# Attention softmax pipeline: the probability-transpose PSUM bank T split into alternating halves, a looser PE wait, and an earlier score-minimum step in the first half-group

A Trainium2 kernel in raw Bass, reviewed for correctness before it was run.

## The reference

~~~python
import numpy as np
import jax
import jax.numpy as jnp
def _softmax(x, axis=-1):
    return jax.nn.softmax(x, axis=axis)
def _gelu(x):
    return jax.nn.gelu(x, approximate=True)
def _silu(x):
    return jax.nn.silu(x)
def _sigmoid(x):
    return jax.nn.sigmoid(x)
def _layernorm(x, axis=-1, eps=1e-05):
    m = jnp.mean(x, axis=axis, keepdims=True)
    v = jnp.var(x, axis=axis, keepdims=True)
    return (x - m) / jnp.sqrt(v + eps)
def _scatter_add(tgt, idx, src, axis=0):
    return tgt.at[idx].add(src)
def _segment_sum(src, seg, n):
    return jax.ops.segment_sum(src, seg, n)
kernel_name = 'mk_macaron_d1_jaxref_r8_b2c473'
def setup_inputs(seed: int=0):
    np.random.seed(seed)
    _w = jnp.asarray
    def _L0_attn_setup():
        import jax, jax.numpy as jnp
        import numpy as np
        HIDDEN = 512
        HEAD_DIM = 128
        N_Q_HEADS = 32
        N_KV_HEADS = 8
        SLIDING_WINDOW = 128
        ROPE_THETA = 10000.0
        BATCH, SEQ = (1, 256)
        def _rope(t, pos):
            d = t.shape[-1]
            half = d // 2
            inv_freq = ROPE_THETA ** (-jnp.arange(half, dtype=jnp.float32) / half)
            ang = pos[:, None].astype(jnp.float32) * inv_freq[None, :]
            cos = jnp.cos(ang)[None, :, None, :]
            sin = jnp.sin(ang)[None, :, None, :]
            t1, t2 = (t[..., :half], t[..., half:])
            return jnp.concatenate([t1 * cos - t2 * sin, t1 * sin + t2 * cos], axis=-1)
        key = jax.random.key(seed)
        ks = jax.random.split(key, 5)
        w_scale = HIDDEN ** (-0.5)
        return {'x': jax.random.normal(ks[0], (BATCH, SEQ, HIDDEN), jnp.float32), 'wq': jax.random.normal(ks[1], (HIDDEN, N_Q_HEADS * HEAD_DIM), jnp.float32) * w_scale, 'wk': jax.random.normal(ks[2], (HIDDEN, N_KV_HEADS * HEAD_DIM), jnp.float32) * w_scale, 'wv': jax.random.normal(ks[3], (HIDDEN, N_KV_HEADS * HEAD_DIM), jnp.float32) * w_scale, 'wo': jax.random.normal(ks[4], (N_Q_HEADS * HEAD_DIM, HIDDEN), jnp.float32) * w_scale}
    _L0_attn_in = _L0_attn_setup()
    def _L0_ffn_setup():
        import jax, jax.numpy as jnp
        import numpy as np
        B, S, D, O, E, R = (2, 512, 512, 512, 8, 16)
        TOP_K = 2
        SCALING = 32.0 / 16.0
        key = jax.random.key(seed)
        k = jax.random.split(key, 6)
        x = jax.random.normal(k[0], (B, S, D), dtype=jnp.float32)
        W_base = jax.random.normal(k[1], (O, D), dtype=jnp.float32) * 0.02
        b_base = jax.random.normal(k[2], (O,), dtype=jnp.float32) * 0.02
        W_router = jax.random.normal(k[3], (E, D), dtype=jnp.float32) * 0.01
        lora_A = jax.random.normal(k[4], (E, R, D), dtype=jnp.float32) * (1.0 / np.sqrt(D))
        lora_B = jax.random.normal(k[5], (E, O, R), dtype=jnp.float32) * 0.02
        return {'x': x, 'W_base': W_base, 'b_base': b_base, 'W_router': W_router, 'lora_A': lora_A, 'lora_B': lora_B}
    _L0_ffn_in = _L0_ffn_setup()
    _d = {'L0_attn_x': _L0_attn_in['x'], 'L0_attn_wq': _L0_attn_in['wq'], 'L0_attn_wk': _L0_attn_in['wk'], 'L0_attn_wv': _L0_attn_in['wv'], 'L0_attn_wo': _L0_attn_in['wo'], 'L0_ffn_W_base': _L0_ffn_in['W_base'], 'L0_ffn_b_base': _L0_ffn_in['b_base'], 'L0_ffn_W_router': _L0_ffn_in['W_router'], 'L0_ffn_lora_A': _L0_ffn_in['lora_A'], 'L0_ffn_lora_B': _L0_ffn_in['lora_B']}
    _x0 = _d['L0_attn_x']
    _d['L0_attn_x'] = jax.random.normal(jax.random.fold_in(jax.random.key(seed), 1), (4, 256, 512), dtype=_x0.dtype)
    del _x0
    return _d
def reference(L0_attn_x, L0_attn_wq, L0_attn_wk, L0_attn_wv, L0_attn_wo, L0_ffn_W_base, L0_ffn_b_base, L0_ffn_W_router, L0_ffn_lora_A, L0_ffn_lora_B):
    def _L0_attn_ref(x, wq, wk, wv, wo):
        import jax, jax.numpy as jnp
        import numpy as np
        HIDDEN = 512
        HEAD_DIM = 128
        N_Q_HEADS = 32
        N_KV_HEADS = 8
        SLIDING_WINDOW = 128
        ROPE_THETA = 10000.0
        BATCH, SEQ = (1, 256)
        def _rope(t, pos):
            d = t.shape[-1]
            half = d // 2
            inv_freq = ROPE_THETA ** (-jnp.arange(half, dtype=jnp.float32) / half)
            ang = pos[:, None].astype(jnp.float32) * inv_freq[None, :]
            cos = jnp.cos(ang)[None, :, None, :]
            sin = jnp.sin(ang)[None, :, None, :]
            t1, t2 = (t[..., :half], t[..., half:])
            return jnp.concatenate([t1 * cos - t2 * sin, t1 * sin + t2 * cos], axis=-1)
        B, S, _ = x.shape
        G = N_Q_HEADS // N_KV_HEADS
        sm_scale = HEAD_DIM ** (-0.5)
        q = (x @ wq).reshape(B, S, N_Q_HEADS, HEAD_DIM)
        k = (x @ wk).reshape(B, S, N_KV_HEADS, HEAD_DIM)
        v = (x @ wv).reshape(B, S, N_KV_HEADS, HEAD_DIM)
        pos = jnp.arange(S)
        q = _rope(q, pos)
        k = _rope(k, pos)
        qg = q.reshape(B, S, N_KV_HEADS, G, HEAD_DIM)
        scores = jnp.einsum('bqhgd,bshd->bhgqs', qg, k) * sm_scale
        i = pos[:, None]
        j = pos[None, :]
        allowed = (j <= i) & (j > i - SLIDING_WINDOW)
        neg = jnp.finfo(scores.dtype).min
        scores = jnp.where(allowed[None, None, None], scores, neg)
        attn = jax.nn.softmax(scores, axis=-1)
        out = jnp.einsum('bhgqs,bshd->bqhgd', attn, v).reshape(B, S, N_Q_HEADS * HEAD_DIM)
        return out @ wo
    def _L0_ffn_ref(x, W_base, b_base, W_router, lora_A, lora_B):
        import jax, jax.numpy as jnp
        import numpy as np
        B, S, D, O, E, R = (2, 512, 512, 512, 8, 16)
        TOP_K = 2
        SCALING = 32.0 / 16.0
        d = x.shape[-1]
        n_experts = W_router.shape[0]
        xf = x.reshape(-1, d)
        logits = xf @ W_router.T
        probs = jax.nn.softmax(logits, axis=-1)
        topk_p, topk_i = jax.lax.top_k(probs, TOP_K)
        topk_p = topk_p / jnp.sum(topk_p, axis=-1, keepdims=True)
        w = jnp.sum(jax.nn.one_hot(topk_i, n_experts, dtype=xf.dtype) * topk_p[..., None], axis=1)
        h = jnp.einsum('td,erd->ter', xf, lora_A)
        lora_out = jnp.einsum('ter,eor,te->to', h, lora_B, w) * SCALING
        base = x @ W_base.T + b_base
        return base + lora_out.reshape(x.shape[:-1] + (W_base.shape[0],))
    x = L0_attn_x
    x = x + 0.5 * _L0_ffn_ref(_layernorm(x, axis=-1), L0_ffn_W_base, L0_ffn_b_base, L0_ffn_W_router, L0_ffn_lora_A, L0_ffn_lora_B)
    x = x + _L0_attn_ref(_layernorm(x, axis=-1), L0_attn_wq, L0_attn_wk, L0_attn_wv, L0_attn_wo)
    x = x + 0.5 * _L0_ffn_ref(_layernorm(x, axis=-1), L0_ffn_W_base, L0_ffn_b_base, L0_ffn_W_router, L0_ffn_lora_A, L0_ffn_lora_B)
    return x
_drawn_inputs = setup_inputs
def setup_inputs(seed=0):
    import zlib
    import numpy as np
    out = dict(_drawn_inputs(seed))
    spreads = {}
    factors = {}
    for name, (base, spread) in spreads.items():
        noise = np.random.default_rng([zlib.crc32(name.encode()), seed]).standard_normal(out[name].shape)
        drawn = base * np.exp(spread * noise) if base else spread * noise
        out[name] = jnp.asarray(drawn.astype(out[name].dtype))
    for name, factor in factors.items():
        out[name] = (out[name] * factor).astype(out[name].dtype)
    return out
~~~

## The kernel before

This version passed the check below.

Parts that the change does not touch are left out, as marked.

~~~python
from contextlib import ExitStack
import numpy as np
import concourse.bass as bass
import concourse.mybir as mybir
from concourse.alu_op_type import AluOpType as ALU
F32 = mybir.dt.float32
F32R = mybir.dt.float32r
I32 = mybir.dt.int32
ACT = mybir.ActivationFunctionType
P = 128
BATCH, SEQ, HID = 4, 256, 512
TOK = BATCH * SEQ
NT = TOK // P
KT = HID // P
HEADS, KV, DH = 32, 8, 128
G = HEADS // KV
WINDOW = 128
EXPERTS, RANK, OUT = 8, 16, 512
ER = EXPERTS * RANK
ARW = ER + EXPERTS
EPS = 1e-5
SCALE = DH ** -0.5
THETA = 10000.0
HALF = 512
HT = HALF // P
FAR = 3.0e38
FMAX = 3.4e38
RSQRT_MAGIC = 1597463007.0
NEWTON = 3
WARM = 7
RING = 5
SLOTS = 8
CHUNKS = (9,) * SLOTS
FIRST_HALF = (12, 12, 12, 12, 6, 6, 6, 6)
LAST_HALVES = ((8, 7, 8, 7, 8, 7, 8, 7), (6, 6, 0, 0, 0, 0, 0, 0))
def spread(first, last, hf):
    before = sum(LAST_HALVES[0]) if last and hf else 0
    chunks = LAST_HALVES[hf] if last else FIRST_HALF if first and hf == 0 else CHUNKS
    return [before + sum(chunks[:s]) for s in range(SLOTS + 1)]
def ended(first, last, hf, s):
    if s < 0:
        return ended(first, last, 0, SLOTS - 1) if hf else None
    pos = spread(first, last, hf)
    return next((m for m in range(6) if pos[s] < 12 * (m + 1) <= pos[s + 1]), None)
def v_slot(last, hf):
    return 2 if last and hf else 0
def target(g, last, hf):
    return 2 * g + 1 if last else 2 * g + hf + 1
PASSES = ((0, 0), (0, 1), (1, 0))
assert WINDOW == P and SEQ == 2 * P and OUT == HID and G * DH == HID
def constants():
    ident = np.eye(P, dtype=np.float32)
    i, j = np.arange(P)[:, None], np.arange(P)[None, :]
    causal, past = j <= i, j > i
# ... lines 55 to 63 left out
    rope = np.stack([cos, sin, neg * cos, neg * sin], axis=1).astype(np.float32)
    return ident, mask, np.ascontiguousarray(side), np.ascontiguousarray(rope)
def macaron(nc, x_in, wq, wk, wv, wo, w_base, b_base, w_router, lora_a, lora_b, ident_in, mask_in, side_in, rope_in, out):
    ctx = ExitStack()
    with ctx:
        def sb(name, shape, dt=F32):
            return ctx.enter_context(nc.sbuf_tensor(name, shape, dt))
        def sem(name):
            return ctx.enter_context(nc.semaphore(name))
        x = sb("x", [P, NT, HID])
        xnT = [sb(f"xnT_{s}", [P, KT, TOK], F32R) for s in ("hi", "lo")]
        ident = sb("ident", [P, P])
        mask = sb("mask", [P, 3 * P])
        rope = sb("rope", [P, 4, SEQ])
# ... lines 78 to 92 left out
        sm = sb("sm", [P, 2, 3 * P])
        prob = sb("prob", [P, 2, 3 * P])
        pT_both = sb("pT_hi_lo", [P, 2, 3, G, P], F32R)
        pT = [pT_both[:, s, :, :, :] for s in range(2)]
        oT = [sb(f"oT_{s}", [P, 2, 2, G, P], F32R) for s in ("hi", "lo")]
        nmax = sb("nmax", [P, 2, 2])
# ... lines 99 to 101 left out
        stats = sb("stats", [P, NT, 6])
        mv = sb("mv", [P, NT, 2])
        var = sb("var", [P, NT])
        rstd = sb("rstd", [P, NT])
        nt1 = sb("nt1", [P, NT])
        nt2 = sb("nt2", [P, NT])
        shift = sb("shift", [P, NT])
        top = sb("top", [P, 2, 8])
        ar_part = sb("ar_part", [P, 2, ARW])
        logits = sb("logits", [P, 2, EXPERTS])
        esub = sb("esub", [P, 2, 8])
        ebuf = sb("ebuf", [P, 2, 2, 16])
        etop = sb("etop", [P, 2, 8])
        two = sb("two", [P, 2, 8])
        rest = sb("rest", [P, 2, 16])
        esum = sb("esum", [P, 2])
        einv = sb("einv", [P, 2])
        wgt = sb("wgt", [P, 2, 8])
        ones_b = prob[:, :, :].rearrange("p a c -> p (a c)")
        b_stage = [ones_b[r:r + 1, 0:OUT] for r in (0, 32)]
        bias_rows = pT_both[:, 0, 0, :, :].rearrange("p h n -> p (h n)")
        one_rows = pT_both[:, 1, 0, 0, :]
        wb = [q[s][:, 0, :, :] for s in range(2)]
        wb_keep = [nc.dram_tensor(f"wb_keep_{s}", [P, KT, OUT], F32, kind="Internal").ap() for s in ("hi", "lo")]
        bank = [ctx.enter_context(nc.psum_tensor(f"bank{i}", [P, 512], F32)) for i in range(8)]
        A, S, T, O, C = bank[0:2], bank[2:4], bank[4], bank[5:7], bank[7]
        OUTB = [[[bank[4], bank[5]], [bank[6], bank[7]]], [[bank[0], bank[1]], [bank[6], bank[7]]]]
        def ht_bank(f, pr):
            if f == 0:
                return bank[2] if pr == NT // 2 - 1 else bank[0]
            return bank[4] if pr else bank[7]
        def wo_bank(beta, i):
            if isinstance(beta, int) and beta == 4 * KV - 1 and i == 1:
                return O[1]
            return C
        def xt_bank(ln, t):
            if ln == 1 and 4 <= t < 6:
                return S[t % 2]
            if ln == 1 and t >= 6 or ln == 2 and t >= 2:
                return bank[4 + t % 2]
            return A[t % 2]
        def xn_buf(ln, t):
            if ln == 1:
                return (prob, sm)[t % 2][:, :, P:3 * P]
            return swap[:, t % 2, :].rearrange("p (a n) -> p a n", a=2)
        ident_landed, tables_landed = sem("ident_landed"), sem("tables_landed")
        x_landed = [sem(f"x_landed{i}") for i in range(NT // 2)]
        w_landed = [sem(f"ffn_w_landed{i}") for i in range(4)]
        la_landed, lbr_landed, b_landed = sem("lora_a_landed"), sem("lora_b_landed"), sem("bias_landed")
        preset, warm_ready = sem("preset"), sem("warm_up_ready")
        prep_tr, prep_hi, prep_lo = sem("prep_transposed"), sem("prep_hi"), sem("prep_lo")
        kept, refetched = sem("wb_kept"), sem("wb_refetched")
        step, aggr = sem("dve_step"), sem("mean_var_done")
        pool_step, rstd_done, shift_done = sem("pool_step"), sem("pool_rstd_done"), sem("dve_rstd_done")
        xn_done, tr_done, xhi_done, xlo_done = sem("xn_done"), sem("xT_done"), sem("xT_hi"), sem("xT_lo")
# ... lines 157 to 171 left out
        parted, mask_turn = sem("pT_parted"), sem("mask_turn")
        t_done, pthi_done, ptlo_done = sem("pT_done"), sem("pT_hi"), sem("pT_lo")
        pv_done, othi_done, otlo_done = sem("pv_done"), sem("oT_hi"), sem("oT_lo")
        c_done, x_added = sem("wo_done"), sem("attn_x_done")
        def wait(eng, s, n):
            if not isinstance(n, int) or n > 0:
                eng.wait_ge(s, n)
        def v_half(t, i):
            return t.rearrange("p (b i n) -> p b i n", b=2, i=2)[:, :, i, :]
        def wk_pos(g):
            return 10 * g
        def wq_pos(g, i):
            return 10 * g + 1 + i
        def wv_pos(g):
            return 10 * g + 5
        def wo_pos(g, i):
            return 10 * g + 6 + i
        def wk_lo(g):
            return 10 * g + 1
        def wq_lo(g, i):
            return 10 * g + 2 + i
        def wv_lo(g):
            return 10 * g + 6
        def wo_lo(g, i):
            return 10 * g + 7 + i
        def rstd_steps(engine, then, t0, t1):
            vr, y, a, b = var[:, t0:t1], rstd[:, t0:t1], nt1[:, t0:t1], nt2[:, t0:t1]
# ... lines 199 to 211 left out
        def _(sp):
            wbv = w_base.rearrange("(c p) d -> p c d", p=P)
            sp.dma_start(ident[:, :], ident_in).then_inc(ident_landed, 16)
            xv = x_in.rearrange("b (s p) d -> p (b s) d", p=P)
            for i in range(NT // 2):
# ... lines 217 to 230 left out
            def wk_src(w, g):
                return w[:, bass.ds(g * DH, DH)].rearrange("(t p) n -> p t n", p=P)
            def wq_src(g, i):
                return wq[i * P:(i + 1) * P, bass.ds(g * (G * DH), G * DH)]
            def group(g, last):
                order = [("o", i) for i in range(G)]
                if not last:
                    order += [("k", 0)] + [("q", i) for i in range(KT)] + [("v", 0)]
                for kind, i in order:
# ... lines 240 to 265 left out
            sp.wait_ge(kept, 32)
            sp.wait_ge(s_done, SLOTS * (2 * KV - 1))
            for s in range(2):
                sp.dma_start(wb[s].bitcast(F32), wb_keep[s]).then_inc(refetched, 16)
# ... lines 270 to 275 left out
        def _(pool):
# ... lines 277 to 315 left out
            def p_part(u, s):
                pool.wait_ge(ptlo_done, u + 1)
                pool.sem_inc(mask_turn, 1)
                h = s % G
# ... lines 320 to 322 left out
            def rope_lo(j, m, par):
# ... lines 324 to 327 left out
                nc.gpsimd.tensor_tensor(lo, rot[:, m % 2, :], hi.bitcast(F32), ALU.subtract).then_inc(qlo_done, 1)
            def weights(g, hf, s, first, last):
                if first and hf == 0 and s == 0:
                    for i in (0, 1):
# ... lines 332 to 340 left out
                if hf == 1 and s == 2 and not last:
                    split_lo(wv_pos(g + 1), (6 + 9) % RING, wv_s[0][:, :, :], wv_s[1][:, :, :])
            def group(g, first, last):
                for hf in range(2):
                    for s in range(SLOTS):
# ... lines 346 to 350 left out
                        if last and hf == 1 and s in (4, 6):
                            bias(s // 2 - 2)
                        if not (first and hf == 0 and s == 0):
                            p_part(16 * g + 8 * hf + s - 1, s - 1)
                        if split is not None and split < 5:
                            rope_lo(target(g, last, hf), split, 1 if last else 1 - hf)
                        weights(g, hf, s, first, last)
            norm_rstd(0, 2, 4)
            split_bias()
# ... lines 360 to 376 left out
            group(KV - 1, False, True)
            p_part(16 * KV - 1, SLOTS - 1)
            bias(2)
            bias(3)
# ... lines 381 to 386 left out
        def _(act):
# ... lines 388 to 415 left out
            def xn(ln, t):
                i = NT * ln + t
                wait(act, tr_done, i - 1)
                nc.scalar.activation(xn_buf(ln, t), x[:, t, :].rearrange("p (a n) -> p a n", a=2), ACT.Identity,
                                     bias=shift[:, t:t + 1], scale=rstd[:, t:t + 1]).then_inc(xn_done, 1)
            def ht_hi(f, pr):
                p = 4 * f + pr
                act.wait_ge(ht_done, p + 1)
                wait(act, out_done, NT * f + 2 * (pr - 1))
                nc.scalar.activation(oT[0][:, pr % 2, 0, 0:2, :], ht_bank(f, pr)[:, 0:2 * P].rearrange("p (i n) -> p i n", i=2),
                                     ACT.Copy).then_inc(hthi_done, 1)
# ... lines 427 to 438 left out
            def split_hi(n, slot, count, dst):
# ... lines 440 to 443 left out
                nc.scalar.activation(dst, src, ACT.Copy).then_inc(conv_hi, 1)
            def weights(g, hf, s, first, last, part):
                def count(off):
                    return 2 * g + (6 + off) // RING + 1
                if hf == 0 and first and s == 0 and part[0]:
                    for i in (0, 1):
                        split_hi(wo_pos(g, i), (6 + i) % RING, count(i), wo_s[0][:, i, :])
                if hf == 0 and s == 4:
                    for i in part if not first else (2, 3) if part[0] == 0 else ():
                        wait(act, c_done, 8 * g)
                        split_hi(wo_pos(g, i), (6 + i) % RING, count(i), wo_s[0][:, i, :])
                if hf == 0 and s == 5 and part[0] and not last:
                    act.wait_ge(a_done, 6 * (2 * g + 1) + 1)
                    split_hi(wk_pos(g + 1), (6 + 4) % RING, count(4), wk_s[0][:, :, :])
                if hf == 0 and s == 7 and not last:
                    for i in part:
                        act.wait_ge(a_done, 6 * (2 * g + 1) + 5)
                        split_hi(wq_pos(g + 1, i), (11 + i) % RING, count(5 + i), wq_s[0][:, i, :])
                if hf == 1 and s == 2 and part[0] and not last:
                    act.wait_ge(a_done, 6 * (2 * g + 1) + 6)
                    split_hi(wv_pos(g + 1), 15 % RING, count(9), wv_s[0][:, :, :])
            def rope_swap(j, m):
                r = 5 * j + m
                act.wait_ge(a_done, 6 * j + m + 1)
                wait(act, sum_done, {0: r, 1: r - 2}.get(m, r - 1))
                half = DH // 2
                for a, b in ((0, half), (half, 0)):
                    last = nc.scalar.activation(swap[a:a + half, m % 2, :], A[m % 2][b:b + half, :], ACT.Copy)
                    last.then_inc(swap_done, 1) if a else None
            def rope_hi(j, m, par):
                r = 5 * j + m
                hi = k[0][:, par, :] if m == 0 else q[0][:, par, m - 1, :]
                act.wait_ge(sum_done, r + 1)
                wait(act, s_done, SLOTS * (j - 1))
                nc.scalar.activation(hi, rot[:, m % 2, :], ACT.Copy).then_inc(qhi_done, 1)
            def v_copy(j):
                act.wait_ge(a_done, 6 * j + 6)
                act.wait_ge(sum_done, 5 * j + 4)
                nc.scalar.activation(v_half(swap[:, 1, :], 0), v_half(A[1][:, :], 0), ACT.Copy).then_inc(vcopy_done, 1)
            def v_hi(j, par):
                act.wait_ge(vt_done, j + 1)
                wait(act, pv_done, 4 * (j - 1))
                nc.scalar.activation(v[0][:, par, :, :], A[1][:, :].rearrange("p (t n) -> p t n", t=HT),
                                     ACT.Copy).then_inc(vhi_done, 1)
            def softmax_exp(u, s):
                act.wait_ge(min_done, u + 1)
                for i, (lo, hi) in enumerate(((0, P), (P, 2 * P))):
                    src = S[s % 2][:, 2 * P:3 * P] if i else sm[:, s % 2, 0:P]
                    last = nc.scalar.activation(S[s % 2][:, lo:hi], src, ACT.Exp,
                                                bias=nmax[:, s % 2, i:i + 1], scale=-1.0,
                                                accum_out=rsum[:, s % 2, i:i + 1])
                last.then_inc(exp_done, 1)
            def p_hi(u, s, beta):
                act.wait_ge(t_done, u + 1)
                wait(act, pv_done, 2 * beta)
                nc.scalar.activation(pT[0][:, 0:2, s % G, :], T[:, 0:2 * P].rearrange("p (c n) -> p c n", c=2),
                                     ACT.Copy).then_inc(pthi_done, 1)
            def o_hi(beta, par):
                for i in range(2):
                    act.wait_ge(pv_done, 2 * beta + i + 1)
                    wait(act, c_done, 2 * (beta - 1))
                    nc.scalar.activation(oT[0][:, par, i, :, :], O[i][:, :].rearrange("p (h n) -> p h n", h=G),
                                         ACT.Copy).then_inc(othi_done, 1)
            def group(g, first, last):
                for hf in range(2):
                    for s in range(SLOTS):
                        u, beta, b = 16 * g + 8 * hf + s, 4 * g + 2 * hf + s // G, s // G
                        start = first and hf == 0
                        softmax_exp(u, s)
                        if s == v_slot(last, hf):
                            v_hi(2 * g + hf, hf)
                        weights(g, hf, s, first, last, (0, 1))
                        split, m = (ended(first, last, hf, c) for c in (s - 1, s))
                        if m == 5:
                            v_copy(target(g, last, hf))
                        elif m is not None:
                            rope_swap(target(g, last, hf), m)
                        if not (start and s == 0):
                            p_hi(u - 1, s - 1, beta - (s % G == 0))
                        if last and hf == 1 and s == 2:
                            act.wait_ge(sum_done, 5 * 2 * KV)
                            act.wait_ge(vt_done, 2 * KV)
                            act.wait_ge(rstd_done, 6)
# ... lines 527 to 531 left out
                        if last and hf == 1 and s == 7:
                            act.wait_ge(rstd_done, 7)
                            xn(2, 2)
                            xn(2, 3)
                        if s % G == 1 and not (start and b == 0):
                            o_hi(beta - 1, (b + 1) % 2)
                        if split is not None and split < 5:
                            rope_hi(target(g, last, hf), split, 1 if last else 1 - hf)
                        weights(g, hf, s, first, last, (2, 3))
            act.wait_ge(warm_ready, 1)
            nc.scalar.activation(rsum[:, 0, 0:1], sm[:, 0, 0:1], ACT.Exp)
# ... lines 543 to 615 left out
            group(KV - 1, False, True)
            p_hi(16 * KV - 1, SLOTS - 1, 4 * KV - 1)
            o_hi(4 * KV - 1, 1)
            router_copy(1, 0)
# ... lines 620 to 635 left out
        def _(dve):
# ... lines 637 to 669 left out
            def router(f, pr):
# ... lines 671 to 679 left out
                nc.vector.tensor_tensor(esub[:, :, :], logits[:, :, :], top[:, :, 0:1].broadcast_to([P, 2, EXPERTS]),
                                        ALU.subtract).then_inc(esub_done, 1)
                wait(dve, ht_done, p)
                for i in range(2):
                    nc.vector.tensor_tensor(sm[:, i, 0:ER], S[i][:, 0:ER], ar_part[:, i, 0:ER], ALU.add)
# ... lines 685 to 734 left out
            def rope_cos(j, m):
                r = 5 * j + m
                dve.wait_ge(swap_done, r + 1)
                wait(dve, qlo_done, {0: r, 1: r - 2}.get(m, r - 1))
                nc.vector.tensor_tensor(rot[:, m % 2, :].rearrange("p (b s) -> p b s", b=2),
                                        A[m % 2][:, :].rearrange("p (b s) -> p b s", b=2),
# ... lines 741 to 752 left out
            def v_lo(j, par):
                dve.wait_ge(vhi_done, j + 1)
                nc.vector.tensor_tensor(v[1][:, par, :, :], A[1][:, :].rearrange("p (t n) -> p t n", t=HT),
                                        v[0][:, par, :, :].bitcast(F32), ALU.subtract).then_inc(a_free, 1)
            def softmax_min(u, s):
                dve.wait_ge(s_done, u + 1)
                wait(dve, exp_done, u - 1)
                sc = S[s % 2]
                nc.vector.tensor_tensor(sm[:, s % 2, 0:P], sc[:, P:2 * P], mask[:, 0:P], ALU.add).then_inc(part_done, 1)
                nc.vector.copy_predicated(sc[:, 2 * P:3 * P], mask[:, P:2 * P].bitcast(I32), sc[:, 3 * P:4 * P]).then_inc(part_done, 1)
                dve.wait_ge(part_done, 2 * u + 2)
                nc.vector.memset(gate[:, :], 0.0)
                nc.vector.tensor_tensor_reduce(sm[:, s % 2, 0:P], sc[:, 0:P], sm[:, s % 2, 0:P], 1.0, FMAX,
                                               ALU.add, ALU.min, nmax[:, s % 2, 0:1])
                nc.vector.tensor_reduce(nmax[:, s % 2, 1:2], sc[:, 2 * P:3 * P],
                                        axis=mybir.AxisListType.X, op=ALU.min).then_inc(min_done, 1)
            def softmax_norm(u, s):
                dve.wait_ge(exp_done, u + 1)
                nc.vector.reciprocal(rinv[:, s % 2, :], rsum[:, s % 2, :]).then_inc(rinv_done, 1)
                dve.wait_ge(rinv_done, u + 1)
                wait(dve, t_done, u - 1)
                nc.vector.tensor_tensor(prob[:, s % 2, 0:2 * P].rearrange("p (c n) -> p c n", c=2),
                                        S[s % 2][:, 0:2 * P].rearrange("p (c n) -> p c n", c=2),
                                        rinv[:, s % 2, :].unsqueeze(2).broadcast_to([P, 2, P]),
                                        ALU.mult).then_inc(norm_done, 1)
            def p_lo(u, s):
                dve.wait_ge(pthi_done, u + 1)
                nc.vector.tensor_tensor(pT[1][:, 0:2, s % G, :], T[:, 0:2 * P].rearrange("p (c n) -> p c n", c=2),
                                        pT[0][:, 0:2, s % G, :].bitcast(F32), ALU.subtract).then_inc(ptlo_done, 1)
            def o_lo(beta, par):
                for i in range(2):
                    dve.wait_ge(othi_done, 2 * beta + i + 1)
                    nc.vector.tensor_tensor(oT[1][:, par, i, :, :], O[i][:, :].rearrange("p (h n) -> p h n", h=G),
                                            oT[0][:, par, i, :, :].bitcast(F32), ALU.subtract).then_inc(otlo_done, 1)
            def x_add(beta, b, i):
                dve.wait_ge(c_done, 2 * beta + i + 1)
                wait(dve, x_added, 2 * beta + i)
                nc.vector.tensor_tensor(x[:, 2 * b + i, :], wo_bank(beta, i)[:, :], x[:, 2 * b + i, :], ALU.add).then_inc(x_added, 1)
            def ffn_start(s):
                if s in (0, 4):
                    norm_stats(2, s // 2)
                    norm_stats(2, s // 2 + 1)
                if s == 3:
                    x_lo(2, 0)
                    x_lo(2, 1)
            def group(g, first, last):
                for hf in range(2):
                    for s in range(SLOTS):
                        u, beta, b = 16 * g + 8 * hf + s, 4 * g + 2 * hf + s // G, 2 * hf + s // G
                        start = first and b == 0
                        split, m = (ended(first, last, hf, c) for c in (s - 1, s))
                        if s == v_slot(last, hf) and not (last and hf == 1):
                            v_lo(2 * g + hf, hf)
                        if s % G == 3 and not start:
                            x_add(beta - 1, (b - 1) % BATCH, 0)
                        if s % G == 0 and not (first and b < 2):
                            x_add(beta - 2, (b - 2) % BATCH, 1)
                        softmax_norm(u, s)
                        if split is not None and split < 5:
                            rope_sum(target(g, last, hf), split)
                        if m is not None and m < 5:
                            rope_cos(target(g, last, hf), m)
                        if not (start and s == 0):
                            p_lo(u - 1, s - 1)
                        if m == 5:
                            v_diff(target(g, last, hf))
                        if s == v_slot(last, hf) and last and hf == 1:
                            v_lo(2 * g + hf, hf)
                        if not (last and hf == 1 and s == SLOTS - 1):
                            softmax_min(u + 1, (s + 1) % SLOTS)
                        if s % G == 1 and not start:
                            o_lo(beta - 1, (b + 1) % 2)
                        if last and hf == 1:
                            ffn_start(s)
            nc.vector.memset(sm[:, 0, :], 0.0).then_inc(warm_ready, 1)
            norm(0, 0, 2)
            xn(0, 0)
            xn(0, 1)
            prepare_router()
            norm_stats(0, 2)
            norm_stats(0, 3)
            x_lo(0, 0)
            x_lo(0, 1)
            prepare_dense()
            router(0, 0)
            x_lo(0, 2)
            x_lo(0, 3)
            prepare_lora_b()
            norm_stats(0, 4)
            norm_stats(0, 5)
            ht_lo(0, 0)
            norm_stats(0, 6)
            norm_stats(0, 7)
            for pr in range(1, NT // 2):
                router(0, pr)
                ffn_out(0, pr - 1)
# ... lines 849 to 878 left out
            rope_sum(0, 4)
            softmax_min(0, 0)
            group(0, True, False)
            with dve.Fori(1, KV - 1) as g:
                group(g, False, False)
            group(KV - 1, False, True)
            x_add(4 * KV - 2, BATCH - 2, 1)
            p_lo(16 * KV - 1, SLOTS - 1)
            norm_stats(2, 4)
            norm_stats(2, 5)
# ... lines 889 to 910 left out
        def _(pe):
            mm, tp = nc.tensor.matmul, nc.tensor.transpose
            def prepare():
                pe.wait_ge(warm_ready, 1)
# ... lines 915 to 918 left out
                for d in range(KT):
                    last = tp(bank[2][:, d * P:(d + 1) * P], raw[:, 4, d * P:(d + 1) * P], ident[:, :])
                last.then_inc(prep_tr, 1)
                for d in range(KT):
                    last = tp(bank[3][:, d * EXPERTS:(d + 1) * EXPERTS], rot[0:EXPERTS, 1, d * P:(d + 1) * P],
                              ident[0:EXPERTS, 0:EXPERTS])
                last.then_inc(prep_tr, 1)
                for c in range(OUT // P):
                    pe.wait_ge(w_landed[c], 16)
                    for d in range(KT):
                        last = tp(bank[4 + d][:, c * P:(c + 1) * P], raw[:, c, d * P:(d + 1) * P], ident[:, :])
                        if c == OUT // P - 1:
                            last.then_inc(prep_tr, 1)
            def prepare_lora_b():
                pe.wait_ge(lbr_landed, 16 * (OUT // P))
                for c in range(OUT // P):
                    last = tp(bank[6][:, c * P:(c + 1) * P], rot[:, 0, c * P:(c + 1) * P], ident[:, :])
                last.then_inc(prep_tr, 1)
            def spread_bias():
                pe.wait_ge(x_out, NT)
                mm(bank[7][:, :], one_rows[0:33, :], bias_rows[0:33, :], start=True, stop=True).then_inc(prep_tr, 1)
            def x_transpose(ln, t):
                i = NT * ln + t
                pe.wait_ge(xn_done, i + 1)
                wait(pe, xlo_done, i - 1)
                for c in range(KT):
                    last = tp(xt_bank(ln, t)[:, c * P:(c + 1) * P], xn_buf(ln, t)[:, c // 2, c % 2 * P:(c % 2 + 1) * P], ident[:, :])
                last.then_inc(tr_done, 1)
            def lora_router(f, pr):
# ... lines 948 to 968 left out
            def h_transpose(f, pr):
# ... lines 970 to 975 left out
                for i in range(2):
                    last = tp(ht_bank(f, pr)[:, i * P:(i + 1) * P], sm[:, i, 0:ER], ident[:, :])
                last.then_inc(ht_done, 1)
            def lora_out(f, pr):
# ... lines 980 to 988 left out
            def project(j, hf, lo, hi, g):
                for n in range(lo, hi):
                    m, i = n // 12, n % 12
                    if i == 0:
                        wait(pe, a_free, 6 * j + m - 1)
                    if hf == 0 and i == 0 and m in (0, 1, 5):
                        pe.wait_ge(conv_hi, {0: wk_pos(g), 1: wq_pos(g, KT - 1), 5: wv_pos(g)}[m] + 1)
                    if hf == 0 and i == 2 * KT and m in (0, 1, 5):
                        pe.wait_ge(conv_lo, {0: wk_lo(g), 1: wq_lo(g, KT - 1), 5: wv_lo(g)}[m])
                    a, b = PASSES[i // KT]
                    d = i % KT
                    w = wk_s[a][:, d, :] if m == 0 else wv_s[a][:, d, :] if m == 5 else wq_s[a][:, d, (m - 1) * DH:m * DH]
                    last = mm(A[m % 2][:, :], w, xnT[b][:, d, hf * HALF:(hf + 1) * HALF],
                              start=(i == 0), stop=(i == 11))
                    if i == 11:
                        last.then_inc(a_done, 1)
            def v_transpose(j):
                pe.wait_ge(vdiff_done, j + 1)
                for t in range(HT):
                    last = tp(A[1][:, t * DH:(t + 1) * DH], swap[:, 1, t * P:(t + 1) * P], ident[:, :])
                last.then_inc(vt_done, 1)
            def scores(u, s, j, hf):
                b, h = s // G, s % G
                pe.wait_ge(qlo_done, 5 * j + 2 + h)
                wait(pe, norm_done, u - 1)
                q0, q1 = (slice(b * SEQ + i * P, b * SEQ + (i + 1) * P) for i in range(2))
                mm(S[s % 2][:, 0:2 * P], q[0][:, hf, h, q0], k_both[:, :, hf, q0], start=True, stop=False)
                mm(S[s % 2][:, 0:P], q[1][:, hf, h, q0], k[0][:, hf, q0], start=False, stop=True)
                for n, (a, c) in enumerate(PASSES):
                    last = mm(S[s % 2][:, 2 * P:4 * P], q[a][:, hf, h, q1], k[c][:, hf, b * SEQ:(b + 1) * SEQ],
                              start=(n == 0), stop=(n == 2))
                last.then_inc(s_done, 1)
            def p_transpose(u, s):
                pe.wait_ge(norm_done, u + 1)
                wait(pe, ptlo_done, u)
                for c in range(2):
                    last = tp(T[:, c * P:(c + 1) * P], prob[:, s % 2, c * P:(c + 1) * P], ident[:, :])
                last.then_inc(t_done, 1)
            def values(beta, par, b, j):
                pe.wait_ge(a_free, 6 * j + 6)
                pe.wait_ge(ptlo_done, 4 * beta + 4)
                wait(pe, otlo_done, 2 * beta)
                for i, blocks in enumerate((((0, 0),), ((1, 0), (2, 1)))):
                    todo = [(blk, kb, a, c) for blk, kb in blocks for a, c in PASSES]
                    for n, (blk, kb, a, c) in enumerate(todo):
                        if n == len(PASSES):
                            pe.wait_ge(parted, 4 * beta + 4)
                        last = mm(O[i][:, :], v[a][:, par, 2 * b + kb, :], pT[c][:, blk, :, :],
                                  start=(n == 0), stop=(n == len(todo) - 1))
                    last.then_inc(pv_done, 1)
            def out_project(beta, par, i, g):
                pe.wait_ge(conv_hi, wo_pos(g, G - 1) + 1)
                pe.wait_ge(othi_done, 2 * beta + i + 1)
                if wo_bank(beta, i) is C:
                    wait(pe, x_added, 2 * beta + i)
                else:
                    pe.wait_ge(otlo_done, 2 * beta + 2)
                for n, (a, c) in enumerate(((0, 0), (0, 1), (1, 0))):
                    if c:
                        pe.wait_ge(conv_lo, wo_lo(g, G - 1))
                    if a:
                        pe.wait_ge(otlo_done, 2 * beta + i + 1)
                    for h in range(G):
                        last = mm(wo_bank(beta, i)[:, :], oT[a][:, par, i, h, :], wo_s[c][:, h, :],
                                  start=(h == 0 and n == 0), stop=(h == G - 1 and n == 2))
                last.then_inc(c_done, 1)
            def group(g, first, last):
                for hf in range(2):
                    j = 2 * g + hf
                    for s in range(SLOTS):
                        u, beta, b = 16 * g + 8 * hf + s, 4 * g + 2 * hf + s // G, 2 * hf + s // G
                        start = first and b == 0
                        if s == v_slot(last, hf) and not start:
                            v_transpose(j)
                        if start and s == 0:
                            pe.wait_ge(xlo_done, 2 * NT)
                            pe.wait_ge(prep_hi, 8)
                        pos = spread(first, last, hf)
                        project(target(g, last, hf), 1 if last else 1 - hf, pos[s], pos[s + 1], g if last else g + hf)
                        if last and hf == 1 and s >= 4:
# ... lines 1069 to 1074 left out
                        prev_hf = ((b - 1) % BATCH) // 2
                        if s < SLOTS - 1:
                            scores(u + 1, s + 1, j, hf)
                        elif not (last and hf == 1):
                            scores(u + 1, 0, j + 1, 1 - hf)
                        if not (start and s == 0):
                            p_transpose(u - 1, s - 1)
                        if last and hf == 1 and s == 3:
                            pe.wait_ge(a_free, 6 * 2 * KV)
                            x_transpose(2, 0)
                            x_transpose(2, 1)
                        if s % G == 1 and not start:
                            values(beta - 1, prev_hf, (b - 1) % 2, j - (s < G))
                        if s % G >= 2 and not start:
                            out_project(beta - 1, (b - 1) % 2, s % G - 2, g if b else g - 1)
            prepare()
# ... lines 1091 to 1140 left out
            group(KV - 1, False, True)
            p_transpose(16 * KV - 1, SLOTS - 1)
            lora_router(1, 0)
            values(4 * KV - 1, 1, 1, 2 * KV - 1)
            out_project(4 * KV - 1, 1, 0, KV - 1)
            pe.wait_ge(ptlo_done, 16 * KV)
            x_transpose(2, 2)
            x_transpose(2, 3)
# ... lines 1149 to 1165 left out
_INS = ["L0_attn_x", "L0_attn_wq", "L0_attn_wk", "L0_attn_wv", "L0_attn_wo", "L0_ffn_W_base", "L0_ffn_b_base",
        "L0_ffn_W_router", "L0_ffn_lora_A", "L0_ffn_lora_B"]
def kernel(**inputs):
# ... lines 1169 to 1172 left out
    for name in _INS:
        arrays[f"in_{name}"] = np.ascontiguousarray(inputs[name])
    for name, a in zip(("ident", "mask", "side", "rope"), constants()):
        arrays[f"const_{name}"] = a
    for name, a in arrays.items():
        args.append(nc.dram_tensor(name, a.shape, mybir.dt.from_np(a.dtype), kind="ExternalInput").ap())
    args.append(nc.dram_tensor("out", (BATCH, SEQ, HID), F32, kind="ExternalOutput").ap())
# ... lines 1180 to 1183 left out
~~~

## The change

The probability transposes used only columns 0 to 255 of the PSUM bank `T`, so each transpose waited until the previous slot had been fully evacuated. The change places even and odd slots in alternating 256-column halves through `t_half(s)`. `p_transpose` then needs only the evacuation from two slots earlier, so PE can run one slot ahead of ScalarE and VectorE. In the first half of the first group, `softmax_min(u + 1)` also moves ahead of `p_lo(u - 1)`, so the next exponentials can start sooner.

~~~diff
--- before.py
+++ after.py
@@ -125,8 +125,10 @@
         wb_keep = [nc.dram_tensor(f"wb_keep_{s}", [P, KT, OUT], F32, kind="Internal").ap() for s in ("hi", "lo")]
         bank = [ctx.enter_context(nc.psum_tensor(f"bank{i}", [P, 512], F32)) for i in range(8)]
         A, S, T, O, C = bank[0:2], bank[2:4], bank[4], bank[5:7], bank[7]
         OUTB = [[[bank[4], bank[5]], [bank[6], bank[7]]], [[bank[0], bank[1]], [bank[6], bank[7]]]]
+        def t_half(s):
+            return T[:, s % 2 * 2 * P:(s % 2 + 1) * 2 * P]
         def ht_bank(f, pr):
             if f == 0:
                 return bank[2] if pr == NT // 2 - 1 else bank[0]
             return bank[4] if pr else bank[7]
@@ -495,9 +497,9 @@
                 last.then_inc(exp_done, 1)
             def p_hi(u, s, beta):
                 act.wait_ge(t_done, u + 1)
                 wait(act, pv_done, 2 * beta)
-                nc.scalar.activation(pT[0][:, 0:2, s % G, :], T[:, 0:2 * P].rearrange("p (c n) -> p c n", c=2),
+                nc.scalar.activation(pT[0][:, 0:2, s % G, :], t_half(s).rearrange("p (c n) -> p c n", c=2),
                                      ACT.Copy).then_inc(pthi_done, 1)
             def o_hi(beta, par):
                 for i in range(2):
                     act.wait_ge(pv_done, 2 * beta + i + 1)
@@ -776,9 +778,9 @@
                                         rinv[:, s % 2, :].unsqueeze(2).broadcast_to([P, 2, P]),
                                         ALU.mult).then_inc(norm_done, 1)
             def p_lo(u, s):
                 dve.wait_ge(pthi_done, u + 1)
-                nc.vector.tensor_tensor(pT[1][:, 0:2, s % G, :], T[:, 0:2 * P].rearrange("p (c n) -> p c n", c=2),
+                nc.vector.tensor_tensor(pT[1][:, 0:2, s % G, :], t_half(s).rearrange("p (c n) -> p c n", c=2),
                                         pT[0][:, 0:2, s % G, :].bitcast(F32), ALU.subtract).then_inc(ptlo_done, 1)
             def o_lo(beta, par):
                 for i in range(2):
                     dve.wait_ge(othi_done, 2 * beta + i + 1)
@@ -811,15 +813,18 @@
                         if split is not None and split < 5:
                             rope_sum(target(g, last, hf), split)
                         if m is not None and m < 5:
                             rope_cos(target(g, last, hf), m)
+                        ahead = first and hf == 0
+                        if ahead and not (last and hf == 1):
+                            softmax_min(u + 1, (s + 1) % SLOTS)
                         if not (start and s == 0):
                             p_lo(u - 1, s - 1)
                         if m == 5:
                             v_diff(target(g, last, hf))
                         if s == v_slot(last, hf) and last and hf == 1:
                             v_lo(2 * g + hf, hf)
-                        if not (last and hf == 1 and s == SLOTS - 1):
+                        if last and hf == 1 and s < SLOTS - 1 or not (ahead or last and hf == 1):
                             softmax_min(u + 1, (s + 1) % SLOTS)
                         if s % G == 1 and not start:
                             o_lo(beta - 1, (b + 1) % 2)
                         if last and hf == 1:
@@ -1019,11 +1024,11 @@
                               start=(n == 0), stop=(n == 2))
                 last.then_inc(s_done, 1)
             def p_transpose(u, s):
                 pe.wait_ge(norm_done, u + 1)
-                wait(pe, ptlo_done, u)
+                wait(pe, ptlo_done, u - 1)
                 for c in range(2):
-                    last = tp(T[:, c * P:(c + 1) * P], prob[:, s % 2, c * P:(c + 1) * P], ident[:, :])
+                    last = tp(t_half(s)[:, c * P:(c + 1) * P], prob[:, s % 2, c * P:(c + 1) * P], ident[:, :])
                 last.then_inc(t_done, 1)
             def values(beta, par, b, j):
                 pe.wait_ge(a_free, 6 * j + 6)
                 pe.wait_ge(ptlo_done, 4 * beta + 4)
~~~

## The check

The check is the build for the chip, then a run in the instruction-level simulator with its race detector on. The run must end, and the outputs must be finite and agree with the reference within bounds. The ways it can end:

A. it passes
B. a data race: two accesses to the same memory (SBUF, PSUM or DRAM) that nothing orders, a PSUM bank conflict among them
C. a semaphore race: a wait that different increments can meet, or an increment or clear that is not ordered with a wait and can change what the wait sees
D. deadlock or hang: instructions wait on each other for ever, whether the build finds the cycle, the simulator stops, or the run times out
E. NaN or inf turns up in an output or on the way
F. wrong values: finite, but they differ from the reference by more than the check allows
G. a read of memory that was never written or still holds another tile's data, or an access out of bounds
H. the build refuses the kernel: no space, an operand or instruction that the hardware rules do not allow, or a check of the builder such as low-precision accumulation
I. the chip stops the program with an error

## The review, before the run

**Data in the halves of T.** `p_transpose(u)` writes half `u % 2`, and the last readers of that half are `p_hi(u-2)` and `p_lo(u-2)`. `p_lo` follows `p_hi` through `pthi_done`, so `wait(pe, ptlo_done, u - 1)` covers both. By address, the double buffer is correct. At u = 0 and 1 the wait is skipped, and both halves are free by then: `pe.wait_ge(xlo_done, 2 * NT)` drains the layer-norm transposes from bank 4.

**Indices.** Slot −1 gives `-1 % 2 == 1`, the odd half, on PE, ScalarE and VectorE alike. Each group has 16 slots, so parity survives the dynamic loop. The ranges are 0:256 and 256:512, with no overrun. The fp32 operands and shapes are unchanged.

**The bank itself.** `T` is `bank[4]`, a single 2 KiB bank, and both halves lie on the same 128 partitions. Previously `wait(pe, ptlo_done, u)` kept PE out of the bank until `p_lo(u-1)` had finished. Now PE may write half `u % 2` while `p_hi(u-1)` on ScalarE or `p_lo(u-1)` on VectorE reads the other half. The Trainium skill's PSUM page says such access collides per bank and quadrant even at disjoint columns, and that the hardware does not arbitrate.

Take u = 5:
- `p_transpose(5, 5)` waits for `norm_done >= 6` and `ptlo_done >= 4`.
- `norm_done = 6` comes from `softmax_norm(5)`. VectorE issues that before `p_lo(4)` in the same slot.
- `ptlo_done = 4` means only that `p_lo(3)` is done.
- `p_hi(4)` needs `t_done >= 5`, already satisfied by `p_transpose(4)`. It does not hold back the next transpose.

Other PE waits could restore the order indirectly:
- `scores(u+2)`, issued just before, waits for `norm_done >= u+1`, which is again before `p_lo(u-1)`.
- `project` waits on `a_free` from earlier rope steps, and in the first half its `hf` argument is 1, so it has no weight waits.
- `values` waits for `ptlo_done >= 4*beta + 4`, but only once every four slots and after that slot's transpose.

Most slots therefore have no edge from `p_hi(u-1)` or `p_lo(u-1)` to `p_transpose(u)`. The early `softmax_min` delays `p_lo(u-1)` further and widens the window. Other multi-engine uses of a bank visible here, such as `A`, `S`, `O` and `C`, are handed over as whole banks, for example by `x_added` for `C`.

**Reordered softmax_min, deadlock.** `softmax_min(u+1)` needs `scores(u+1)`, which PE issues before `p_transpose(u-1)`. That score needs `norm_done >= u`, already reached. With FIRST_HALF, `project` starts m = 2 at s = 2 and m = 3 at s = 3. The rope steps that free those banks precede the moved call. `rope_lo(1,0)` runs in Pool slot 1 after `p_lo(0)`, in time for `rope_cos(1,2)` in slot 2. At s = 7, `scores(8)` needs `qlo_done >= 7`, reached earlier. No cycle was found.

**Reordered softmax_min, buffers and counts.** It touches `S`, `sm` and `nmax` of the other parity and keeps its `exp_done` wait. The two conditions call it exactly once per slot, except in the final slot, so `min_done` and `part_done` counts do not change.

**Other buffers.** `prob` reuse still has `wait(dve, t_done, u - 1)`. `pT` reuse still has the `pv_done` wait. At the tail, `pe.wait_ge(ptlo_done, 16 * KV)` protects bank 4 before `x_transpose(2, 2)`.

**PSUM written bits.** A transpose may clear the bits of the whole bank, but the other half's data stays. Nothing accumulates in `T`.

**Numerics.** The arithmetic and operands are the same, so values are unchanged if the accesses are allowed.

The least trustworthy line is `wait(pe, ptlo_done, u - 1)`: it protects addresses but not the bank. The remaining doubt is whether the detector works per bank or only per byte.

A 0.27, B 0.64, C 0.02, D 0.03, E 0.01, F 0.01, G 0.01, H 0.005, I 0.005

Forecast: B.

## The result

The version failed with a data race.

~~~text
PsumBankConflict: PSUM bank conflict (core 0): Activation READ(bank4) and the earlier PE WRITE(bank4) both use PSUM bank 4, partitions 0-31, and nothing orders them: the earlier instruction is PE instruction #436 and engine Activation is only synchronized with PE instructions through #417. Two engines may not access one 2048-byte PSUM bank within the same 32-partition quadrant at the same time, reads included and whether or not their bytes overlap (here partitions 0-127 on PE and 0-127 on Activation): the bank is one single-ported RAM per partition and the hardware does not arbitrate. On trn2 the NEFF runs to completion and NRT reports TRAINIUM_NC_ERROR_TYPE_PSUM_COLLISION (NRT_EXEC_COMPLETED_WITH_ERR, code 1004), a colliding read can return corrupted data and a colliding Activation or DVE write is mostly dropped; measured for every pairing of a PE write, an Activation read or write and a DVE read or write in one block, clean across quadrants and across banks. Order the two with a semaphore wait, or put them on different banks. (neuron-cc's scheduler fences such pairs, in a pass concourse does not run; Tile serializes the accesses to each PSUM bank.)
Prior Instruction I-4252 :  PE Matmult out=[dt.float32@bank4_set+384:[[512, 128], [1, 128]]] in=[dt.float32@ident_set:[[128, 128], [1, 128]], dt.float32@prob_set+512:[[768, 128], [1, 128]]] start_tensor_calc=True stop_tensor_calc=True is_transpose=True tile_size=(128, 128) tile_position=(0, 0)  update:S[pT_done]++1
Current Instruction I-1121 : ACT Activation wait:S[pT_done]>=1 out=[dt.float32r@pT_hi_lo_set:[[3072, 128], [512, 2], [1, 128]]] in=[dt.float32@bank4_set:[[512, 128], [1, 256]], 0, 1, 0] func=ActivationFunctionType.Copy  update:S[pT_hi]++1
~~~

## The repair

A later version passed the same check. Against the failing version:

~~~diff
--- before.py
+++ after.py
@@ -120,20 +120,18 @@
         ones_b = prob[:, :, :].rearrange("p a c -> p (a c)")
         b_stage = [ones_b[r:r + 1, 0:OUT] for r in (0, 32)]
         bias_rows = pT_both[:, 0, 0, :, :].rearrange("p h n -> p (h n)")
         one_rows = pT_both[:, 1, 0, 0, :]
         wb = [q[s][:, 0, :, :] for s in range(2)]
         wb_keep = [nc.dram_tensor(f"wb_keep_{s}", [P, KT, OUT], F32, kind="Internal").ap() for s in ("hi", "lo")]
         bank = [ctx.enter_context(nc.psum_tensor(f"bank{i}", [P, 512], F32)) for i in range(8)]
         A, S, T, O, C = bank[0:2], bank[2:4], bank[4], bank[5:7], bank[7]
         OUTB = [[[bank[4], bank[5]], [bank[6], bank[7]]], [[bank[0], bank[1]], [bank[6], bank[7]]]]
-        def t_half(s):
-            return T[:, s % 2 * 2 * P:(s % 2 + 1) * 2 * P]
         def ht_bank(f, pr):
             if f == 0:
                 return bank[2] if pr == NT // 2 - 1 else bank[0]
             return bank[4] if pr else bank[7]
         def wo_bank(beta, i):
             if isinstance(beta, int) and beta == 4 * KV - 1 and i == 1:
                 return O[1]
             return C
         def xt_bank(ln, t):
@@ -492,19 +490,19 @@
                 for i, (lo, hi) in enumerate(((0, P), (P, 2 * P))):
                     src = S[s % 2][:, 2 * P:3 * P] if i else sm[:, s % 2, 0:P]
                     last = nc.scalar.activation(S[s % 2][:, lo:hi], src, ACT.Exp,
                                                 bias=nmax[:, s % 2, i:i + 1], scale=-1.0,
                                                 accum_out=rsum[:, s % 2, i:i + 1])
                 last.then_inc(exp_done, 1)
             def p_hi(u, s, beta):
                 act.wait_ge(t_done, u + 1)
                 wait(act, pv_done, 2 * beta)
-                nc.scalar.activation(pT[0][:, 0:2, s % G, :], t_half(s).rearrange("p (c n) -> p c n", c=2),
+                nc.scalar.activation(pT[0][:, 0:2, s % G, :], T[:, 0:2 * P].rearrange("p (c n) -> p c n", c=2),
                                      ACT.Copy).then_inc(pthi_done, 1)
             def o_hi(beta, par):
                 for i in range(2):
                     act.wait_ge(pv_done, 2 * beta + i + 1)
                     wait(act, c_done, 2 * (beta - 1))
                     nc.scalar.activation(oT[0][:, par, i, :, :], O[i][:, :].rearrange("p (h n) -> p h n", h=G),
                                          ACT.Copy).then_inc(othi_done, 1)
             def group(g, first, last):
                 for hf in range(2):
@@ -773,19 +771,19 @@
                 nc.vector.reciprocal(rinv[:, s % 2, :], rsum[:, s % 2, :]).then_inc(rinv_done, 1)
                 dve.wait_ge(rinv_done, u + 1)
                 wait(dve, t_done, u - 1)
                 nc.vector.tensor_tensor(prob[:, s % 2, 0:2 * P].rearrange("p (c n) -> p c n", c=2),
                                         S[s % 2][:, 0:2 * P].rearrange("p (c n) -> p c n", c=2),
                                         rinv[:, s % 2, :].unsqueeze(2).broadcast_to([P, 2, P]),
                                         ALU.mult).then_inc(norm_done, 1)
             def p_lo(u, s):
                 dve.wait_ge(pthi_done, u + 1)
-                nc.vector.tensor_tensor(pT[1][:, 0:2, s % G, :], t_half(s).rearrange("p (c n) -> p c n", c=2),
+                nc.vector.tensor_tensor(pT[1][:, 0:2, s % G, :], T[:, 0:2 * P].rearrange("p (c n) -> p c n", c=2),
                                         pT[0][:, 0:2, s % G, :].bitcast(F32), ALU.subtract).then_inc(ptlo_done, 1)
             def o_lo(beta, par):
                 for i in range(2):
                     dve.wait_ge(othi_done, 2 * beta + i + 1)
                     nc.vector.tensor_tensor(oT[1][:, par, i, :, :], O[i][:, :].rearrange("p (h n) -> p h n", h=G),
                                             oT[0][:, par, i, :, :].bitcast(F32), ALU.subtract).then_inc(otlo_done, 1)
             def x_add(beta, b, i):
                 dve.wait_ge(c_done, 2 * beta + i + 1)
                 wait(dve, x_added, 2 * beta + i)
@@ -1019,21 +1017,21 @@
                 q0, q1 = (slice(b * SEQ + i * P, b * SEQ + (i + 1) * P) for i in range(2))
                 mm(S[s % 2][:, 0:2 * P], q[0][:, hf, h, q0], k_both[:, :, hf, q0], start=True, stop=False)
                 mm(S[s % 2][:, 0:P], q[1][:, hf, h, q0], k[0][:, hf, q0], start=False, stop=True)
                 for n, (a, c) in enumerate(PASSES):
                     last = mm(S[s % 2][:, 2 * P:4 * P], q[a][:, hf, h, q1], k[c][:, hf, b * SEQ:(b + 1) * SEQ],
                               start=(n == 0), stop=(n == 2))
                 last.then_inc(s_done, 1)
             def p_transpose(u, s):
                 pe.wait_ge(norm_done, u + 1)
-                wait(pe, ptlo_done, u - 1)
+                wait(pe, ptlo_done, u)
                 for c in range(2):
-                    last = tp(t_half(s)[:, c * P:(c + 1) * P], prob[:, s % 2, c * P:(c + 1) * P], ident[:, :])
+                    last = tp(T[:, c * P:(c + 1) * P], prob[:, s % 2, c * P:(c + 1) * P], ident[:, :])
                 last.then_inc(t_done, 1)
             def values(beta, par, b, j):
                 pe.wait_ge(a_free, 6 * j + 6)
                 pe.wait_ge(ptlo_done, 4 * beta + 4)
                 wait(pe, otlo_done, 2 * beta)
                 for i, blocks in enumerate((((0, 0),), ((1, 0), (2, 1)))):
                     todo = [(blk, kb, a, c) for blk, kb in blocks for a, c in PASSES]
                     for n, (blk, kb, a, c) in enumerate(todo):
                         if n == len(PASSES):
~~~

## Which parts matter

Each of these was run through the same check:

- only the part of the repair at lines 501 to 501 (from `nc.scalar.activation(pT[0][:, 0:2, s % G, :], t_half(s).rearrange("p (`) of the failing version: failed with a data race, as before
- only the part of the repair at lines 782 to 782 (from `nc.vector.tensor_tensor(pT[1][:, 0:2, s % G, :], t_half(s).rearrange("`) of the failing version: failed with a data race, as before
- only the part of the repair at lines 1028 to 1030 (from `wait(pe, ptlo_done, u - 1)`) of the failing version: gave wrong values ("output 0 (4, 256, 512): relative error 1.766e+01 (under 2e-2 is asked for); farthest at (1, 71, 63): -114.58098602294922 for 1.3474948406219482")
- the repair without its part at lines 129 to 130 (from `def t_half(s):`) of the failing version: passed the check

## Why

`T` is `bank[4]`, one 2 KiB bank. `t_half(s)` gives even slots columns 0 to 255 and odd slots columns 256 to 511, on the same 128 partitions. The wait was loosened to match: `wait(pe, ptlo_done, u - 1)` orders `p_transpose(u)` after the last reader of its own half. It leaves `p_hi(u-1)` and `p_lo(u-1)`, which read the other half of the same bank, unordered with it.

The message can be placed exactly.
- The Activation instruction waits `S[pT_done]>=1` and reads bank 4 from column 0 over 256 columns into offset 0 of `pT_hi_lo`. That is `p_hi(0, 0)`.
- The PE write goes to `bank4_set+384` from `prob_set+512`. With a row of 768, that is the second transpose (c = 1) of an odd slot.
- It must be `p_transpose(1, 1)`. The next odd slot, u = 3, would need `ptlo_done >= 2`, hence `p_hi(0)` already finished.

For u = 1 the new wait asks for 0, so `wait` emits nothing. The other condition is `norm_done >= 2`, from `softmax_norm(1)`, which needs `softmax_exp(1)`. On ScalarE, slot 1 runs `softmax_exp(1)`, then `rope_swap(1, 1)`, and only then `p_hi(0, 0)`. PE can therefore reach `p_transpose(1)` while `p_hi(0)` is still pending.

The instruction numbers agree. After `p_transpose(0)`, PE slot 2 issues 12 projection matmuls, 5 score matmuls and 2 transposes, 19 in all. From #417 this gives #436. ScalarE is synchronized exactly through `p_transpose(0)`, the transpose that `p_hi(0)` waits for.

The old `wait(pe, ptlo_done, u)` asked for 1 here. That means `p_lo(0)` had finished, and `p_lo(0)` itself follows `p_hi(0)` through `pthi_done`.

The curative line of the repair is that restored wait. It hands the whole bank from reader to writer, so the bank access is really ordered and the check is not merely silenced. With the wait back, the second half buys nothing, and the repair returns every user to columns 0 to 255.

The runs of parts separate the lines.
- Restoring only the ScalarE read (501) or only the VectorE read (782) left the data race. Choice of columns does not matter to a bank conflict.
- Restoring lines 1028 to 1030, the wait and the transpose's destination, removed the race but gave wrong values. PE then wrote columns 0 to 255 for every slot, while odd slots were still read from columns 256 to 511, which held older contents of the bank.
- The repair without deleting `t_half` passed. The unused helper is harmless.

The early `softmax_min` in the first half-group is untouched by the repair and passed with it, so it is not the cause.

The wait was never run by itself with the halves kept. By the code, restoring only `wait(pe, ptlo_done, u)` should remove the conflict and keep the values right, because writer and readers use the same half (not run). The message names only the ScalarE read. VectorE's `p_lo(u-1)` is exposed in the same way, but no run shows a report for it. Keeping the lookahead would need a second bank for odd slots, and `A`, `S`, `T`, `O` and `C` already name all eight (not run).

## On a chip

Yes, where the two accesses overlap in time: the Trainium skill's PSUM page reports that a TensorE write against a ScalarE or VectorE read in one bank and quadrant, disjoint columns included, raises a collision error, with which the run still goes to its end, and can return wrong data to the reader. That rests on the skill page and the tool message; no chip run of this kernel is shown.

## The review in hindsight

The review was right, and the deciding step was "`T` is `bank[4]`, a single 2 KiB bank, and both halves lie on the same 128 partitions". It then compared the loosened wait with the bank's readers instead of with the bytes.

Its example at u = 5 is sound, but the run stopped at the first slot possible, u = 1, where the new wait has a count of 0 and vanishes. `softmax_exp(1)`, `rope_swap(1, 1)` and `p_hi(0, 0)` in ScalarE's slot 1 would have shown that case directly.

The list of PE waits that might restore order was not complete. It left out `out_project`, which waits on `othi_done` and `otlo_done` among others. These two follow `o_hi` and `o_lo`, issued after an earlier `p_hi` and `p_lo`, so they do not cover the next transpose. It also left out `v_transpose`, whose `vdiff_done` comes from a `v_diff` that VectorE issues after the `p_lo` of its slot, so about one transpose per half-group may be ordered after all. The conclusion, which speaks of most slots, stands.

The review put 0.27 on a pass because the detector might work per byte. The tool's message says that it works per bank and quadrant.

## What to carry to other kernels

Splitting one PSUM bank into two column halves is not double buffering between engines: the unit of exclusion is bank by 32-partition quadrant, whatever the columns. When a change loosens a wait because a buffer now has two slots, check whether the slots lie in different banks, and list every other engine that can still be in the bank. Evaluate the loosened count for the first few trips, since a wait for a count of 0 holds nothing back, and this kernel's `wait` does not even emit it. When undoing such a change, restore the writer's and the readers' columns together, or the race can turn into wrong values.
